# A change to a kernel

A Trainium2 kernel in raw Bass. Each change is traced through the code before it is run; then its result is given, and at the end why.

## The inputs

From the reference program:

~~~python
kernel_name = 'mk_adj_resnorm_d2_adj_512_10e2f9'
_drawn_inputs = setup_inputs
def setup_inputs(seed: int = 0):
    np.random.seed(seed)
    _w = jnp.asarray
    def _rec_inputs():
        import jax
        import jax.numpy as jnp
        _gk = jax.random.key(seed)
        x = -0.0005207 + 1.001 * jax.random.normal(jax.random.fold_in(_gk, 1), (16, 1024, 512), jnp.float32)
        _w = (1.0 + jnp.arange(1024, dtype=jnp.float32)) ** -0.5
        _w = _w / _w.mean()
        _pij = jnp.clip(0.015625 * _w[:, None] * _w[None, :], 0.0, 1.0)
        _a = jax.random.uniform(jax.random.fold_in(_gk, 2), (16, 1024, 1024)) < _pij
        _a = jnp.logical_or(_a, jnp.eye(1024, dtype=bool))
        _af = _a.astype(jnp.float32)
        adj = _af
        return x, adj
    x, adj = _rec_inputs()
    def _L0_gnn_setup():
        import jax, jax.numpy as jnp
        import numpy as np
        N = 4096
        F_IN = 512
        UNITS = 64
        HEADS = 8
        NEG_BIG = -10000000000.0
        key = jax.random.key(seed)
        ks = jax.random.split(key, 7)
        X = jax.random.normal(ks[0], (1, N, F_IN), dtype=jnp.float32)
        A = (jax.random.uniform(ks[1], (1, N, N)) < 0.008).astype(jnp.float32)
        A = jnp.maximum(A, jnp.eye(N, dtype=jnp.float32)[None])
        glorot = lambda k, shp: jax.random.uniform(k, shp, jnp.float32, -1.0, 1.0) * jnp.sqrt(6.0 / (shp[-2] + shp[-1]))
        W = glorot(ks[2], (HEADS, F_IN, UNITS))
        b = jnp.zeros((HEADS, UNITS), dtype=jnp.float32)
        a_self = glorot(ks[3], (HEADS, UNITS, 1))[..., 0]
        a_neigh = glorot(ks[4], (HEADS, UNITS, 1))[..., 0]
        return {'X': X, 'A': A, 'W': W, 'b': b, 'a_self': a_self, 'a_neigh': a_neigh}
    _L0_gnn_all = _L0_gnn_setup()
    _L0_gnn_in = {k: v for k, v in _L0_gnn_all.items() if k in ('W', 'b', 'a_self', 'a_neigh', )}
    del _L0_gnn_all
    def _L1_gnn_setup():
        import jax, jax.numpy as jnp
        import numpy as np
        EPS = 1e-06
        key = jax.random.key(seed)
        k1, k2, k3 = jax.random.split(key, 3)
        B, N, F, O = (8, 4096, 512, 512)
        x = jax.random.normal(k1, (B, N, F), dtype=jnp.float32)
        adj = jax.random.uniform(k2, (B, N, N), dtype=jnp.float32)
        W = jax.random.normal(k3, (O, 2 * F), dtype=jnp.float32) * (1.0 / np.sqrt(2 * F))
        return {'x': x, 'adj': adj, 'W': W}
    _L1_gnn_all = _L1_gnn_setup()
    _L1_gnn_in = {k: v for k, v in _L1_gnn_all.items() if k in ('W', )}
    del _L1_gnn_all
    return {
        "x": x,
        "adj": adj,
        "L0_gnn_W": _L0_gnn_in["W"],
        "L0_gnn_b": _L0_gnn_in["b"],
        "L0_gnn_a_self": _L0_gnn_in["a_self"],
        "L0_gnn_a_neigh": _L0_gnn_in["a_neigh"],
        "L1_gnn_W": _L1_gnn_in["W"],
    }
def setup_inputs(seed=0):
    import zlib
    import numpy as np
    out = dict(_drawn_inputs(seed))
    spreads = {'L0_gnn_b': (0.0, 0.1)}
    factors = {}
    for name, (base, spread) in spreads.items():
        noise = np.random.default_rng([zlib.crc32(name.encode()), seed]).standard_normal(out[name].shape)
        drawn = base * np.exp(spread * noise) if base else spread * noise
        out[name] = jnp.asarray(drawn.astype(out[name].dtype))
    for name, factor in factors.items():
        out[name] = (out[name] * factor).astype(out[name].dtype)
    return out
~~~

## The kernel

This version passes the check below. Parts that the changes do not touch are left out, as marked.

~~~python
from contextlib import ExitStack
import concourse.bass as bass
from concourse import mybir
F32 = mybir.dt.float32
F32R = mybir.dt.float32r
BF16 = mybir.dt.bfloat16
F16 = mybir.dt.float16
ALU = mybir.AluOpType
ACT = mybir.ActivationFunctionType
AX = mybir.AxisListType
P = 128
LN_EPS = 1e-5
DEG_EPS = 1e-6
SLOPE = 0.2
STEP = 2.0 ** 100
X1_SCALE = 2.0 ** 11
MASK_SLOTS = 6
STEP_SLOTS = 3
PARTS = 3
class Signal:
    def __init__(self, sem, per_batch):
        self.sem, self.per_batch = sem, per_batch
    def wait(self, engine, batch, count):
        assert 0 < count <= self.per_batch
        engine.wait_ge(self.sem, batch * self.per_batch + count)
def gat_sage_kernel(nc, x, adj, gat_w, gat_b, gat_self, gat_neigh, sage_w, out):
    B, N, D = x.shape
    H, _, U = gat_w.shape
    T = N // P
    KC = D // P
    HALF = T // 2
    U1 = U + 1
    HU = H * U
    SC = 2 * H
    BANK = 512
    TPB = BANK // P
    QPB = 3
    GROUPS = (T + QPB - 1) // QPB
    lower_by, made = {}, [0, 0]
    for h in range(H):
        for jt in range(T):
            by_pool = jt in (1, 4) or (jt == 6 and h < H - 1)
            made[by_pool] += 1
            lower_by[h, jt] = by_pool, made[by_pool]
    NDVE, NPOOL = made
    AGG_BANKS = ((0, 1, 2, 6), (7, 3, 0, 1))
    O1_BANKS = (4, 6)
    FIRST, SECOND = slice(0, HALF), slice(HALF, T)
    CHAIN = 5 + 4 * T
    with ExitStack() as ctx:
        def sb(name, shape, dt):
            return ctx.enter_context(nc.sbuf_tensor(name, shape, dt))
        def sem(name):
            return ctx.enter_context(nc.semaphore(name))
# ... lines 55 to 62 left out
        wah_wide = sb("wah_wide", [P, (KC - 1) * SC + P], F32R)
        wal_wide = sb("wal_wide", [P, (KC - 1) * SC + P], F32R)
        wah, wal = (w[:, 0:KC * SC].rearrange("p (c n) -> p c n", c=KC) for w in (wah_wide, wal_wide))
        w1h = sb("w1h", [P, 2 * KC, D], F32R)
        w1l = sb("w1l", [P, 2 * KC, D], F32R)
        xs = sb("xs", [P, T, D], F32)
        x1_parts = sb("x1_parts", [P, 2, T, D], F16)
        x1h, x1l = x1_parts[:, 0], x1_parts[:, 1]
        pool32 = x1_parts[:, :, :, :].rearrange("p k t d -> p (k t d)").bitcast(F32)
        def head_buffer(k):
            return pool32[:, k * 2 * T * U1:(k + 1) * 2 * T * U1].rearrange("p (k t u) -> p k t u", k=2, t=T)
        val32 = head_buffer(0)
        weighted = head_buffer(1).rearrange("p k t u -> p (k t u)").rearrange("p (t k u) -> p t k u", k=2, u=U1)
        feat = sb("feat", [P, T, H, U1], F32)
        trh = sb("trh", [P, KC, HALF * P], F32R)
        trl = sb("trl", [P, KC, HALF * P], F32R)
        adj_nat = sb("adj_nat", [P, 2, N], F32)
        adj_bf = sb("adj_bf", [P, 2, N], BF16)
        adj_t = sb("adj_t", [P, T, N], BF16)
        sc_row = sb("sc_row", [SC, N], F32)
        sc_hl = sb("sc_hl", [48, N], F32R)
        s_bc = sb("s_bc", [P, N], F32)
# ... lines 85 to 100 left out
        rden = sb("rden", [P, T, H], F32)
# ... lines 102 to 105 left out
        rs = sb("rs", [P, T], F32)
# ... lines 107 to 111 left out
        nb = sb("nb", [P, T], F32)
# ... lines 113 to 123 left out
        bank = [ctx.enter_context(nc.psum_tensor(f"bank{k}", [P, BANK], F32)) for k in range(6)]
        pair = ctx.enter_context(nc.psum_tensor("pair", [P, 2 * BANK], F32))
# ... lines 126 to 133 left out
        def signal(name, per_batch):
            return Signal(sem(name), per_batch)
# ... lines 136 to 161 left out
        val_f32 = signal("val_f32", 2 * H)
        val_p0 = signal("val_p0", H + 1)
        val_rest0 = signal("val_rest0", 2)
        val_rest = signal("val_rest", H - 1)
        val_p1 = signal("val_p1", H + 1)
        val_p2 = signal("val_p2", H + 1)
        sums_ps = signal("sums_ps", H * GROUPS)
        weighted_ok = signal("weighted_ok", H * GROUPS)
        head_ok = signal("head_ok", H - 1)
        last_head_ok = signal("last_head_ok", 1)
        deg_ps = signal("deg_ps", 1)
        deg_max = signal("deg_max", 1)
        rdeg_ok = signal("rdeg_ok", 1)
        rden_ok = signal("rden_ok", 1)
        ln0_norm = signal("ln0_norm", T)
        ln0_sum = signal("ln0_sum", T)
        ln0_mv = signal("ln0_mv", T)
        ln0_sd = signal("ln0_sd", T)
        ln0_nb = signal("ln0_nb", T)
        x1_ok = signal("x1_ok", T)
        x1_hi = signal("x1_hi", T)
        x1_lo = signal("x1_lo", T)
        agg_ps = signal("agg_ps", 2 * KC)
# ... lines 185 to 197 left out
        def rows(v):
            return v.rearrange("h u -> (h u)").partition_broadcast(P)
        def col(c):
            return slice(c * P, (c + 1) * P)
        N_CONST = 10
        turnstile = sem("turnstile")
        def stand(engine):
            engine.sem_inc(turnstile, 1)
        block = ctx.enter_context(nc.Block())
        @block.sync
        def _(sp):
            for c in range(KC):
                sp.dma_start(w_raw[:, c, :].rearrange("p (h u) -> p h u", h=H),
                             gat_w[:, col(c), :].rearrange("h p u -> p h u")).then_inc(w_in[0], 16)
            sp.dma_start(a_bc[:, 0, :], rows(gat_self)).then_inc(w_in[1], 16)
            sp.dma_start(a_bc[:, 1, :], rows(gat_neigh)).then_inc(w_in[1], 16)
# ... lines 214 to 217 left out
            def load_x(b, t):
                sp.dma_start(xs[:, t, :], x[b, t * P:(t + 1) * P, :]).then_inc(x_in[t].sem, 16)
            def load_adj(b, t):
                sp.dma_start(adj_nat[:, t % 2, :], adj[b, t * P:(t + 1) * P, :]).then_inc(a_in[t % 2], 16)
            def store_y(b, t):
                y_ok.wait(sp, b, t + 1)
                sp.dma_start(out[b, t * P:(t + 1) * P, :], y_out[:, t % 2, :]).then_inc(y_stored[t % 2], 16)
            def load_late_adj(b):
                for t in range(2, T):
                    adj_cast.wait(sp, b, t - 1)
                    load_adj(b, t)
# ... lines 229 to 248 left out
        def _(pool):
# ... lines 250 to 254 left out
            for base in (0, -32):
                pool.affine_select(out=pick32, in_=pick32, compare_op=ALU.not_equal, fill=1.0,
                                   base=base, pattern=[[-1, H]],
                                   channel_multiplier=1).then_inc(pool_const, 1)
                pool.wait_ge(pool_const, 3 if base == 0 else 4)
            pool.tensor_copy(pick[:], pick32).then_inc(consts, 1)
            pool.wait_ge(consts, 1)
# ... lines 262 to 269 left out
            def value_rest(b, h):
                val_f32.wait(pool, b, 2 * h + 2)
                val_p0.wait(pool, b, h + 2)
                pool.tensor_tensor(val32, val32, val[:, h % 2, 0], ALU.subtract).then_inc(val_rest.sem, 1)
            def add_branches(b, h):
                weighted_ok.wait(pool, b, (h + 1) * GROUPS)
                pool.tensor_tensor(feat[:, :, h, :], weighted[:, :, 0, :], weighted[:, :, 1, :],
                                   ALU.add).then_inc(head_ok.sem, 1)
            with pool.Fori(0, B) as b:
                for h in range(H):
                    for jt in range(T):
                        by_pool, _ = lower_by[h, jt]
                        if not by_pool:
                            continue
                        g = h * T + jt
                        mask1.wait(pool, b, g + 1)
                        pool.tensor_tensor(mask[:, 1, g % MASK_SLOTS], adj_t[:, jt, :],
                                           mask[:, 0, g % MASK_SLOTS],
                                           ALU.subtract).then_inc(mask2_pool.sem, 1)
                        if jt == 1 and h + 1 < H:
                            value_rest(b, h + 1)
                        if jt == 4 and h >= 1:
                            add_branches(b, h - 1)
                def norm(t):
                    if t >= 2:
                        ln0_sum.wait(pool, b, t - 1)
                    pool.tensor_tensor(z[:, t % 2].rearrange("p (h u) -> p h u", h=H), feat[:, t, :, 0:U],
                                       rden[:, t, :].unsqueeze(2).broadcast_to([P, H, U]),
                                       ALU.mult).then_inc(ln0_norm.sem, 1)
                def x1_low(t):
                    x1_hi.wait(pool, b, t + 1)
                    pool.tensor_tensor(x1l[:, t, :], xs[:, t, :], x1h[:, t, :], ALU.subtract).then_inc(x1_lo.sem, 1)
                rden_ok.wait(pool, b, 1)
                last_head_ok.wait(pool, b, 1)
                ln0_norm.wait(pool, b, 1)
                norm(1)
                norm(2)
                for t in range(T):
                    x1_low(t)
                    if t + 3 < T:
                        norm(t + 3)
        @block.scalar
        def _(act):
            def copy(o, i, s, scale=1.0):
                act.activation(o, i, ACT.Copy, scale=scale).then_inc(s, 1)
            for c in range(2 * KC):
                act.wait_ge(w1_ps, c + 1)
                copy(w1h[:, c, :], bank[c % 2][:], w1_hi)
            def value_p0(b, h, tiles=slice(0, T)):
                val_f32.wait(act, b, 2 * h + (1 if tiles.stop == HALF else 2))
                if h >= 2:
                    sums_ps.wait(act, b, (h - 1) * GROUPS)
                copy(val[:, h % 2, 0, :, tiles], val32[:, :, tiles], val_p0.sem)
            def value_p1(b, h, tiles=slice(0, T)):
                if h == 0:
                    val_rest0.wait(act, b, 1 if tiles.stop == HALF else 2)
                else:
                    val_rest.wait(act, b, h)
                copy(val[:, h % 2, 1, :, tiles], val32[:, :, tiles], val_p1.sem)
            with act.Fori(0, B) as b:
                def x_high(t):
                    xt_ps.wait(act, b, t + 1)
                    if t == HALF:
                        sc_ps.wait(act, b, 1)
                    if t >= HALF:
                        ft_ps.wait(act, b, t - HALF + 1)
                    copy(trh[:, :, col(t % HALF)], bank[t % 2][:].rearrange("p (k n) -> p k n", k=KC), xt_hi.sem)
                def cast_adj(t):
                    act.wait_ge(a_in[t % 2], b * (16 * T // 2) + 16 * (t // 2) + 16)
                    if t >= 2:
                        at_ps.wait(act, b, t - 1)
                    copy(adj_bf[:, t % 2], adj_nat[:, t % 2], adj_cast.sem)
                def score_rows(i):
                    sc_ps.wait(act, b, i + 1)
                    half = slice(i * HALF * P, (i + 1) * HALF * P)
                    copy(sc_row[:, half], bank[6][0:SC, :], sc_f32.sem)
                    copy(sc_hl[0:SC, half], bank[6][0:SC, :], sc_hi.sem)
                def self_scores(h):
                    sb_ps.wait(act, b, h + 1)
                    if h >= 1:
                        stepped.wait(act, b, h * T)
                    copy(s_bc[:], pair[:], sb_sb.sem)
                    sb_sb.wait(act, b, h + 1)
                def make_step(g):
                    h, jt = divmod(g, T)
                    if g >= STEP_SLOTS:
                        mask1.wait(act, b, g - STEP_SLOTS + 1)
                    act.activation(step[:, g % STEP_SLOTS], s_bc[:], ACT.Relu, scale=STEP,
                                   bias=n_step[:, jt, h:h + 1]).then_inc(stepped.sem, 1)
                def weight_exp(o, a, k):
                    weights_in.wait(act, b, 4)
                    act.activation(o, a[:], ACT.Exp, scale=k).then_inc(weights.sem, 1)
                cast_adj(0)
                cast_adj(1)
# ... lines 364 to 379 left out
                weight_exp(key_w[:, 0], dn, 1.0)
                weight_exp(key_w[:, 1], dn, SLOPE)
                value_p0(b, 0, FIRST)
                weight_exp(qry_w[:, 0], ts_lo, 1.0 - SLOPE)
                weight_exp(qry_w[:, 1], ts_hi, SLOPE - 1.0)
                self_scores(0)
                value_p1(b, 0, FIRST)
                make_step(0)
                make_step(1)
                value_p0(b, 0, SECOND)
                make_step(2)
                value_p1(b, 0, SECOND)
                for h in range(H):
                    if h >= 1:
                        self_scores(h)
                    for jt in range(T):
                        g = h * T + jt
                        if g >= 3:
                            make_step(g)
                        if jt == 3 and h + 1 < H:
                            value_p0(b, h + 1)
                        if jt == 5 and h + 1 < H:
                            value_p1(b, h + 1)
                def x1_high(t):
                    ln0_nb.wait(act, b, t + 1)
                    act.activation(xs[:, t, :], xs[:, t, :], ACT.Identity, bias=nb[:, t:t + 1],
                                   scale=rs[:, t:t + 1]).then_inc(x1_ok.sem, 1)
                    x1_ok.wait(act, b, t + 1)
                    copy(x1h[:, t, :], xs[:, t, :], x1_hi.sem)
                def x1t_high(t):
                    x1t_ps.wait(act, b, t + 1)
                    if t >= 1:
                        o1_ps.wait(act, b, t)
                    copy(x1t_h[:], bank[5][:].rearrange("p (k n) -> p k n", k=KC), x1t_hi.sem)
                for t in range(T):
                    ln0_mv.wait(act, b, t + 1)
                    act.activation(sd[:, t:t + 1], mv[:, t, 1:2], ACT.Sqrt, bias=eps[:, 0:1],
                                   scale=1.0 / X1_SCALE ** 2).then_inc(ln0_sd.sem, 1)
                    x1_high(t)
                    if t == 3:
                        x1t_high(0)
                def agg_high(half):
                    for f in range(KC):
                        agg_ps.wait(act, b, half * KC + f + 1)
                        copy(trh[:, f, :], bank[AGG_BANKS[half][f]][:], aggt_hi.sem)
                def by_degree(t):
                    if t == 0:
                        rdeg_ok.wait(act, b, 1)
                    o2_ps.wait(act, b, t + 1)
                    if t >= 2:
                        o_sum.wait(act, b, t - 1)
                    copy(o2s[:, t % 2], bank[2][:], o2_sb.sem, rdeg[:, t:t + 1])
                def ln1_root(t):
                    ln1_mv.wait(act, b, t + 1)
                    act.activation(sd1[:, t % 2:t % 2 + 1], mv1[:, t % 2, 1:2], ACT.Sqrt,
                                   bias=eps[:, 1:2]).then_inc(ln1_sd.sem, 1)
                agg_high(0)
                x1t_high(1)
# ... lines 438 to 447 left out
        def _(dve):
# ... lines 449 to 455 left out
            for c in range(KC):
                for k in range(2):
                    dve.tensor_tensor(prod[:, 0], w_raw[:, c, :], a_bc[:, k, :], ALU.mult).then_inc(wa_step, 1)
                    dve.wait_ge(wa_step, n + 1)
                    dve.tensor_reduce(wa32[:, c, k * H:(k + 1) * H], prod[:, 0].rearrange("p (h u) -> p h u", h=H),
                                      AX.X, ALU.add).then_inc(wa_step, 1)
                    dve.wait_ge(wa_step, n + 2)
                    n += 2
# ... lines 464 to 467 left out
            for c in range(2 * KC):
                dve.wait_ge(w1_hi, c + 1)
                dve.tensor_tensor(w1l[:, c, :], bank[c % 2][:], w1h[:, c, :].bitcast(F32),
                                  ALU.subtract).then_inc(w1_lo, 1)
            def value_f32(b, h, tiles):
                if h >= 1:
                    val_p2.wait(dve, b, h + 1)
                dve.tensor_tensor(val32[:, :, tiles], feat[:, tiles, h, :].unsqueeze(1).broadcast_to([P, 2, HALF, U1]),
                                  key_w[:, :, tiles, h:h + 1].to_broadcast([P, 2, HALF, U1]),
                                  ALU.mult).then_inc(val_f32.sem, 1)
            def value_rest0(b, tiles):
                count = 1 if tiles.stop == HALF else 2
                val_p0.wait(dve, b, count)
                val_f32.wait(dve, b, count)
                dve.tensor_tensor(val32[:, :, tiles], val32[:, :, tiles], val[:, 0, 0, :, tiles],
                                  ALU.subtract).then_inc(val_rest0.sem, 1)
            def value_p2(b, h, tiles=slice(0, T)):
                if h == 0:
                    val_rest0.wait(dve, b, 1 if tiles.stop == HALF else 2)
                val_p1.wait(dve, b, 1 if tiles.stop == HALF else h + 2)
                dve.tensor_tensor(val[:, h % 2, 2, :, tiles], val32[:, :, tiles], val[:, h % 2, 1, :, tiles],
                                  ALU.subtract).then_inc(val_p2.sem, 1)
            def weigh_sums(b, h):
                if h >= 1:
                    head_ok.wait(dve, b, h)
                for k in range(GROUPS):
                    q0, q1 = k * QPB, min(T, (k + 1) * QPB)
                    sums_ps.wait(dve, b, h * GROUPS + k + 1)
                    dve.tensor_tensor(
                        weighted[:, q0:q1], bank[3 * (h % 2) + k][:, 0:(q1 - q0) * 2 * U1].rearrange(
                            "p (q k u) -> p q k u", k=2, u=U1),
                        qry_w[:, :, q0:q1, h:h + 1].rearrange("p k q o -> p q k o").to_broadcast(
                            [P, q1 - q0, 2, U1]), ALU.mult).then_inc(weighted_ok.sem, 1)
            dve.wait_ge(w_in[2], 16)
            with dve.Fori(0, B) as b:
                steps = [0]
                def link(ins):
                    ins.then_inc(chain.sem, 1)
                    steps[0] += 1
                def linked():
                    chain.wait(dve, b, steps[0])
                link(dve.memset(feat[:, :, :, U:U1], 1.0))
                def x_low(t):
                    xt_hi.wait(dve, b, t + 1)
                    c = t % HALF
                    dve.tensor_tensor(trl[:, :, col(c)], bank[t % 2][:].rearrange("p (k n) -> p k n", k=KC),
                                      trh[:, :, col(c)].bitcast(F32), ALU.subtract).then_inc(xt_lo.sem, 1)
                def adj_rows(t):
                    at_ps.wait(dve, b, t + 1)
                    dve.tensor_copy(adj_t[:, :, col(t)],
                                    bank[2 + t % 2][:].bitcast(BF16).rearrange("p (k n) -> p k n", k=T)).then_inc(
                        at_sb.sem, 1)
                def score_low(i):
                    half = slice(i * HALF * P, (i + 1) * HALF * P)
                    sc_hi.wait(dve, b, i + 1)
                    dve.tensor_tensor(sc_hl[32:32 + SC, half], bank[6][0:SC, :],
                                      sc_hl[0:SC, half].bitcast(F32), ALU.subtract).then_inc(sc_lo.sem, 1)
                def feature_rows(t):
                    ft_ps.wait(dve, b, t + 1)
                    dve.tensor_tensor(feat[:, t, :, 0:U], bank[4 + t % 2][:].rearrange("p (h u) -> p h u", h=H),
                                      bias_bc[:].rearrange("p (h u) -> p h u", h=H), ALU.add).then_inc(ft_sb.sem, 1)
                adj_rows(0)
                x_low(0)
# ... lines 531 to 573 left out
                at_sb.wait(dve, b, T)
                ft_sb.wait(dve, b, HALF)
                weights.wait(dve, b, 2)
                value_f32(b, 0, FIRST)
                feature_rows(6)
                value_rest0(b, FIRST)
                def mask_upper(g):
                    h, jt = divmod(g, T)
                    stepped.wait(dve, b, g + 1)
                    if g >= MASK_SLOTS:
                        h0, j0 = divmod(g - MASK_SLOTS, T)
                        if j0 == T - 1:
                            sums_ps.wait(dve, b, (h0 + 1) * GROUPS)
                        else:
                            mask_used.wait(dve, b, h0 * (T - 1) + j0 + 1)
                    dve.tensor_tensor(mask[:, 0, g % MASK_SLOTS], step[:, g % STEP_SLOTS], adj_t[:, jt, :],
                                      ALU.min).then_inc(mask1.sem, 1)
                def mask_lower(g):
                    h, jt = divmod(g, T)
                    if not lower_by[h, jt][0]:
                        mask1.wait(dve, b, g + 1)
                        dve.tensor_tensor(mask[:, 1, g % MASK_SLOTS], adj_t[:, jt, :], mask[:, 0, g % MASK_SLOTS],
                                          ALU.subtract).then_inc(mask2_dve.sem, 1)
                mask_upper(0)
                value_p2(b, 0, FIRST)
                mask_lower(0)
                feature_rows(7)
                mask_upper(1)
                ft_sb.wait(dve, b, T)
                value_f32(b, 0, SECOND)
                mask_upper(2)
                value_rest0(b, SECOND)
                mask_lower(2)
                value_p2(b, 0, SECOND)
                for g in range(3, H * T):
                    h, jt = divmod(g, T)
                    mask_upper(g)
                    if g >= 4:
                        mask_lower(g - 1)
                    if jt == (0 if h else 3) and h + 1 < H:
                        value_f32(b, h + 1, FIRST)
                        value_f32(b, h + 1, SECOND)
                    if jt == 2 and h >= 1:
                        weigh_sums(b, h - 1)
                    if jt == 6 and h + 1 < H:
                        value_p2(b, h + 1)
                mask_lower(H * T - 1)
                head_ok.wait(dve, b, H - 1)
                link(dve.reciprocal(rden[:, :, 0:H - 1].unsqueeze(3), feat[:, :, 0:H - 1, U:U1]))
                weigh_sums(b, H - 1)
                weighted_ok.wait(dve, b, H * GROUPS)
                dve.tensor_tensor(feat[:, :, H - 1, :], weighted[:, :, 0, :], weighted[:, :, 1, :],
                                  ALU.add).then_inc(last_head_ok.sem, 1)
                last_head_ok.wait(dve, b, 1)
                dve.reciprocal(rden[:, :, H - 1:H].unsqueeze(3), feat[:, :, H - 1:H, U:U1]).then_inc(rden_ok.sem, 1)
                linked()
                rden_ok.wait(dve, b, 1)
                dve.tensor_tensor(z[:, 0].rearrange("p (h u) -> p h u", h=H), feat[:, 0, :, 0:U],
                                  rden[:, 0, :].unsqueeze(2).broadcast_to([P, H, U]),
                                  ALU.mult).then_inc(ln0_norm.sem, 1)
                def ln0_stats(t):
                    ln0_norm.wait(dve, b, t + 1)
                    dve.scalar_tensor_tensor(out=xs[:, t, :], in0=z[:, t % 2], scalar=0.0, in1=xs[:, t, :],
                                             op0=ALU.max, op1=ALU.add).then_inc(ln0_sum.sem, 1)
                    ln0_sum.wait(dve, b, t + 1)
                    link(dve.bn_stats(stats[:, t % 2], xs[:, t, :]))
                    linked()
                    stand(dve)
                    dve.bn_aggr(mv[:, t, :], stats[:, t % 2]).then_inc(ln0_mv.sem, 1)
                def ln0_factors(t):
                    ln0_sd.wait(dve, b, t + 1)
                    link(dve.reciprocal(rs[:, t:t + 1], sd[:, t:t + 1]))
                    linked()
                    dve.scalar_tensor_tensor(out=nb[:, t:t + 1], in0=mv[:, t, 0:1], scalar=-1.0, in1=rs[:, t:t + 1],
                                             op0=ALU.mult, op1=ALU.mult).then_inc(ln0_nb.sem, 1)
                def x1t_low(t):
                    x1t_hi.wait(dve, b, t + 1)
                    dve.tensor_tensor(x1t_l[:], bank[5][:].rearrange("p (k n) -> p k n", k=KC),
                                      x1t_h[:].bitcast(F32), ALU.subtract).then_inc(x1t_lo.sem, 1)
                for t in range(T):
                    ln0_stats(t)
                    ln0_factors(t)
                    if t == 0:
                        deg_ps.wait(dve, b, 1)
                        dve.tensor_scalar(degc[:], bank[7][:, 0:T], DEG_EPS, None, ALU.max).then_inc(deg_max.sem, 1)
                        deg_max.wait(dve, b, 1)
                        dve.reciprocal(rdeg[:], degc[:]).then_inc(rdeg_ok.sem, 1)
                    if t == 4:
                        x1t_low(0)
                def ln1(t):
                    s = t % 2
                    if t >= 2:
                        y_ok.wait(dve, b, t - 1)
                    o2_sb.wait(dve, b, t + 1)
                    dve.tensor_tensor(z[:, s], bank[O1_BANKS[s]][:], o2s[:, s], ALU.add).then_inc(o_sum.sem, 1)
                    o_sum.wait(dve, b, t + 1)
                    dve.scalar_tensor_tensor(out=z[:, s], in0=z[:, s], scalar=0.0, in1=xs[:, t, :],
                                             op0=ALU.max, op1=ALU.add).then_inc(res_ok.sem, 1)
                    res_ok.wait(dve, b, t + 1)
                    link(dve.bn_stats(stats[:, s], z[:, s]))
                    linked()
                    stand(dve)
                    dve.bn_aggr(mv1[:, s], stats[:, s]).then_inc(ln1_mv.sem, 1)
                def ln1_end(t):
                    s = t % 2
                    ln1_sd.wait(dve, b, t + 1)
                    link(dve.reciprocal(rs1[:, s:s + 1], sd1[:, s:s + 1]))
                    linked()
                    dve.wait_ge(y_stored[s], b * (16 * T // 2) + 16 * (t // 2) + 16)
                    dve.tensor_scalar(y_out[:, s], z[:, s], mv1[:, s, 0:1], rs1[:, s:s + 1],
                                      ALU.subtract, ALU.mult).then_inc(y_ok.sem, 1)
                def agg_low(half):
                    for f in range(KC):
                        aggt_hi.wait(dve, b, half * KC + f + 1)
                        dve.tensor_tensor(trl[:, f, :], bank[AGG_BANKS[half][f]][:], trh[:, f, :].bitcast(F32),
                                          ALU.subtract).then_inc(aggt_lo.sem, 1)
# ... lines 690 to 702 left out
        def _(pe):
            def mm(o, l, r, start, stop):
                return pe.matmul(o, l, r, start=start, stop=stop, skip_group_check=True)
            pe.wait_ge(consts, 1)
            pe.wait_ge(w_in[3], 16)
            for f in range(2 * KC):
                if f >= 2:
                    pe.wait_ge(w1_lo, f - 1)
                for c in range(KC):
                    ins = pe.transpose(bank[f % 2][:, col(c)], sage_raw[:, c, f * P:(f + 1) * P], ident[:])
                ins.then_inc(w1_ps, 1)
            pe.wait_ge(w1_lo, 2 * KC)
            pe.wait_ge(w_ready, 4)
            pe.wait_ge(consts, N_CONST)
            def split_product(o, lh, ll, rh, rl, first=True, last=True):
                n = len(lh)
                for k in range(n):
                    for i, (a, c) in enumerate(((lh[k], rh[k]), (lh[k], rl[k]), (ll[k], rh[k]))):
                        ins = mm(o, a, c, first and k == 0 and i == 0, last and k == n - 1 and i == 2)
                return ins
            with pe.Fori(0, B) as b:
                def features(t):
                    xt_lo.wait(pe, b, t + 1)
                    if t >= 2:
                        ft_sb.wait(pe, b, t - 1)
                    c = t % HALF
                    split_product(bank[4 + t % 2][:], [trh[:, k, col(c)] for k in range(KC)],
                                  [trl[:, k, col(c)] for k in range(KC)], [w0h[:, k, :] for k in range(KC)],
                                  [w0l[:, k, :] for k in range(KC)]).then_inc(ft_ps.sem, 1)
                def scores(i):
                    xt_lo.wait(pe, b, (i + 1) * HALF)
                    if i == 1:
                        sc_f32.wait(pe, b, 1)
                        sc_lo.wait(pe, b, 1)
                    split_product(bank[6][:], [wah_wide[:, k * SC:k * SC + P] for k in range(KC)],
                                  [wal_wide[:, k * SC:k * SC + P] for k in range(KC)],
                                  [trh[:, k, :] for k in range(KC)],
                                  [trl[:, k, :] for k in range(KC)]).then_inc(sc_ps.sem, 1)
                def turn_x(t):
                    x_in[t].wait(pe, b, 16)
                    if t >= 2:
                        xt_lo.wait(pe, b, t - 1)
                    for k in range(KC):
                        ins = pe.transpose(bank[t % 2][:, col(k)], xs[:, t, col(k)], ident[:])
                    ins.then_inc(xt_ps.sem, 1)
                def turn_adj(t):
                    adj_cast.wait(pe, b, t + 1)
                    if t >= 2:
                        at_sb.wait(pe, b, t - 1)
                    for jt in range(T):
                        ins = pe.transpose(bank[2 + t % 2][:].bitcast(BF16)[:, col(jt)], adj_bf[:, t % 2, col(jt)],
                                           ident_bf[:])
                    ins.then_inc(at_ps.sem, 1)
                turn_adj(0)
                turn_x(0)
# ... lines 758 to 778 left out
                for t in range(T):
                    ins = pe.transpose(bank[7][:, t * SC:(t + 1) * SC], sc_row[:, col(t)], ident[0:SC, 0:SC])
                ins.then_inc(nat_ps.sem, 1)
                turn_adj(5)
                turn_adj(6)
                diag_ok.wait(pe, b, 1)
                sc_lo.wait(pe, b, 2)
                mm(bank[6][:, 0:SC], ones16[:], diag16[:], True, True).then_inc(max_ps.sem, 1)
                turn_adj(7)
                features(6)
                def broadcast(h):
                    if h == 0:
                        nat_sb.wait(pe, b, 1)
                        weights_in.wait(pe, b, 4)
                    else:
                        sb_sb.wait(pe, b, h)
                    for i in range(2):
                        ins = mm(bank[6 + i], pick[:, h:h + 1].to_broadcast([48, P]),
                                 sc_hl[:, i * BANK:(i + 1) * BANK], True, True)
                    ins.then_inc(sb_ps.sem, 1)
                broadcast(0)
                features(7)
                for h in range(H):
                    val_p2.wait(pe, b, h + 2 if h else 1)
                    if h >= 2:
                        weighted_ok.wait(pe, b, (h - 1) * GROUPS)
                    for jt in range(T):
                        g = h * T + jt
                        if h == 0 and jt == HALF:
                            val_p2.wait(pe, b, 2)
                        by_pool, count = lower_by[h, jt]
                        (mask2_pool if by_pool else mask2_dve).wait(pe, b, count)
                        mask1.wait(pe, b, g + 1)
                        for q in range(T):
# ... lines 813 to 821 left out
                            if jt == T - 1 and (i == QPB - 1 or q == T - 1):
                                ins.then_inc(sums_ps.sem, 1)
                        if jt < T - 1:
                            ins.then_inc(mask_used.sem, 1)
                        if jt == 1 and h + 1 < H:
                            broadcast(h + 1)
                    if h == H - 1:
                        sb_sb.wait(pe, b, H)
                        for q in range(T):
                            for jt in range(T):
                                ins = mm(bank[7][:, q:q + 1], adj_t[:, jt, col(q)], ones_bf[:], jt == 0, jt == T - 1)
                        ins.then_inc(deg_ps.sem, 1)
                def aggregate(half, f, jt):
                    for i, r in enumerate((x1h, x1l)):
                        ins = mm(bank[AGG_BANKS[half][f]][:], r[:, jt, col(f)],
                                 adj_t[:, jt, half * HALF * P:(half + 1) * HALF * P],
                                 jt == 0 and i == 0, jt == T - 1 and i == 1)
                    if jt == T - 1:
                        ins.then_inc(agg_ps.sem, 1)
                def turn_x1(t):
                    if t >= 1:
                        x1t_lo.wait(pe, b, t)
                    for k in range(KC):
                        ins = pe.transpose(bank[5][:, col(k)], xs[:, t, col(k)], ident[:])
                    ins.then_inc(x1t_ps.sem, 1)
                def own(t):
                    x1t_lo.wait(pe, b, t + 1)
                    if t >= 2:
                        o_sum.wait(pe, b, t - 1)
                    split_product(bank[O1_BANKS[t % 2]][:], [x1t_h[:, k, :] for k in range(KC)],
                                  [x1t_l[:, k, :] for k in range(KC)], [w1h[:, k, :] for k in range(KC)],
                                  [w1l[:, k, :] for k in range(KC)]).then_inc(o1_ps.sem, 1)
                def neighbours(t):
                    aggt_lo.wait(pe, b, (t // HALF + 1) * KC)
                    if t >= 1:
                        o2_sb.wait(pe, b, t)
                    c = t % HALF
                    split_product(bank[2][:], [trh[:, k, col(c)] for k in range(KC)],
                                  [trl[:, k, col(c)] for k in range(KC)], [w1h[:, KC + k, :] for k in range(KC)],
                                  [w1l[:, KC + k, :] for k in range(KC)]).then_inc(o2_ps.sem, 1)
                for jt in range(T):
                    x1_lo.wait(pe, b, jt + 1)
                    for f in range(KC):
                        aggregate(0, f, jt)
                    if jt == 0:
                        deg_max.wait(pe, b, 1)
                    for f in range(2):
                        aggregate(1, f, jt)
                    if jt == 1:
                        turn_x1(0)
                    if jt == 4:
                        own(0)
                turn_x1(1)
                for t in range(T):
                    if t < 2:
                        aggt_lo.wait(pe, b, t + 1)
                        for jt in range(T):
                            aggregate(1, 2 + t, jt)
                    neighbours(t)
                    if t + 1 < T:
                        own(t + 1)
                    if t + 2 < T:
                        turn_x1(t + 2)
                res_ok.wait(pe, b, T)
_INS = ["x", "adj", "L0_gnn_W", "L0_gnn_b", "L0_gnn_a_self", "L0_gnn_a_neigh", "L1_gnn_W"]
def kernel(**inputs):
    import numpy as _np
# ... lines 889 to 893 left out
    for name in _INS:
        a = _np.ascontiguousarray(inputs[name])
        arrays[f"in_{name}_dram"] = a
        args.append(nc.dram_tensor(f"in_{name}_dram", a.shape, _mybir.dt.from_np(a.dtype), kind="ExternalInput").ap())
    out = nc.dram_tensor("out_0_dram", inputs["x"].shape, _mybir.dt.float32, kind="ExternalOutput").ap()
# ... lines 899 to 902 left out
~~~

## The check

Each version is built for the chip and then run in the instruction-level simulator with its race detector on. The run must end, and the outputs must be finite and agree with the reference within bounds. A version can fail by a data race, a semaphore race, a deadlock, NaN or inf, wrong values, a read of memory that it has not written, or a refusal by the build. The simulator fills memory that was never written with NaN and refuses most reads of bytes that still belong to an earlier tile. The race detector takes semaphore waits and drains, with what follows from them, as order. Queue order serves between TensorE's matmuls and transposes, except in the row-tile case below; on another engine it does not order a compute instruction's write after an earlier compute instruction's read, whatever the distance. It also counts as data races, when nothing orders them, two engines on one PSUM bank and 32-partition quadrant, reads included; two matmuls from different row tiles of one tiling mode into one bank and quadrant; and two Pool instructions in which different Q7 cores both read or both write the same 16 partitions, the cores being counted from each operand's start partition. A wait on an engine's compute instruction covers its earlier compute instructions. Most reads of SBUF or PSUM bytes last written under another tensor's name are refused, padding included.

## Change 1, to the kernel above

~~~diff
--- before.py
+++ after.py
@@ -39,7 +39,7 @@
     lower_by, made = {}, [0, 0]
     for h in range(H):
         for jt in range(T):
-            by_pool = jt in (1, 4) or (jt == 6 and h < H - 1)
+            by_pool = jt in ((2, 4, 6) if h == 0 else (1, 4) if h == H - 1 else (1, 4, 6))
             made[by_pool] += 1
             lower_by[h, jt] = by_pool, made[by_pool]
     NDVE, NPOOL = made
@@ -168,11 +168,11 @@
         sums_ps = signal("sums_ps", H * GROUPS)
         weighted_ok = signal("weighted_ok", H * GROUPS)
         head_ok = signal("head_ok", H - 1)
-        last_head_ok = signal("last_head_ok", 1)
+        last_head_ok = signal("last_head_ok", 2)
         deg_ps = signal("deg_ps", 1)
         deg_max = signal("deg_max", 1)
         rdeg_ok = signal("rdeg_ok", 1)
-        rden_ok = signal("rden_ok", 1)
+        rden_ok = signal("rden_ok", 2)
         ln0_norm = signal("ln0_norm", T)
         ln0_sum = signal("ln0_sum", T)
         ln0_mv = signal("ln0_mv", T)
@@ -286,7 +286,7 @@
                         pool.tensor_tensor(mask[:, 1, g % MASK_SLOTS], adj_t[:, jt, :],
                                            mask[:, 0, g % MASK_SLOTS],
                                            ALU.subtract).then_inc(mask2_pool.sem, 1)
-                        if jt == 1 and h + 1 < H:
+                        if jt == (1 if h else 4) and h + 1 < H:
                             value_rest(b, h + 1)
                         if jt == 4 and h >= 1:
                             add_branches(b, h - 1)
@@ -297,7 +297,7 @@
                                        rden[:, t, :].unsqueeze(2).broadcast_to([P, H, U]),
                                        ALU.mult).then_inc(ln0_norm.sem, 1)
                 def x1_low(t):
-                    x1_hi.wait(pool, b, t + 1)
+                    x1_ok.wait(pool, b, t + 1)
                     pool.tensor_tensor(x1l[:, t, :], xs[:, t, :], x1h[:, t, :], ALU.subtract).then_inc(x1_lo.sem, 1)
                 rden_ok.wait(pool, b, 1)
                 last_head_ok.wait(pool, b, 1)
@@ -306,6 +306,9 @@
                 norm(2)
                 for t in range(T):
                     x1_low(t)
+                    if t == 0:
+                        rden_ok.wait(pool, b, 2)
+                        last_head_ok.wait(pool, b, 2)
                     if t + 3 < T:
                         norm(t + 3)
         @block.scalar
@@ -386,26 +389,28 @@
                 value_p1(b, 0, FIRST)
                 make_step(0)
                 make_step(1)
+                make_step(2)
                 value_p0(b, 0, SECOND)
-                make_step(2)
+                make_step(3)
                 value_p1(b, 0, SECOND)
                 for h in range(H):
                     if h >= 1:
                         self_scores(h)
                     for jt in range(T):
                         g = h * T + jt
-                        if g >= 3:
+                        if g >= 4:
                             make_step(g)
-                        if jt == 3 and h + 1 < H:
+                        if jt == (3 if h else 5) and h + 1 < H:
                             value_p0(b, h + 1)
-                        if jt == 5 and h + 1 < H:
+                        if jt == (5 if h else 7) and h + 1 < H:
                             value_p1(b, h + 1)
-                def x1_high(t):
+                def x1_parts_of(t):
                     ln0_nb.wait(act, b, t + 1)
+                    act.activation(x1h[:, t, :], xs[:, t, :], ACT.Identity, bias=nb[:, t:t + 1],
+                                   scale=rs[:, t:t + 1]).then_inc(x1_hi.sem, 1)
+                    x1_hi.wait(act, b, t + 1)
                     act.activation(xs[:, t, :], xs[:, t, :], ACT.Identity, bias=nb[:, t:t + 1],
                                    scale=rs[:, t:t + 1]).then_inc(x1_ok.sem, 1)
-                    x1_ok.wait(act, b, t + 1)
-                    copy(x1h[:, t, :], xs[:, t, :], x1_hi.sem)
                 def x1t_high(t):
                     x1t_ps.wait(act, b, t + 1)
                     if t >= 1:
@@ -415,7 +420,7 @@
                     ln0_mv.wait(act, b, t + 1)
                     act.activation(sd[:, t:t + 1], mv[:, t, 1:2], ACT.Sqrt, bias=eps[:, 0:1],
                                    scale=1.0 / X1_SCALE ** 2).then_inc(ln0_sd.sem, 1)
-                    x1_high(t)
+                    x1_parts_of(t)
                     if t == 3:
                         x1t_high(0)
                 def agg_high(half):
@@ -487,10 +492,10 @@
                 val_p1.wait(dve, b, 1 if tiles.stop == HALF else h + 2)
                 dve.tensor_tensor(val[:, h % 2, 2, :, tiles], val32[:, :, tiles], val[:, h % 2, 1, :, tiles],
                                   ALU.subtract).then_inc(val_p2.sem, 1)
-            def weigh_sums(b, h):
+            def weigh_sums(b, h, groups=range(GROUPS)):
                 if h >= 1:
                     head_ok.wait(dve, b, h)
-                for k in range(GROUPS):
+                for k in groups:
                     q0, q1 = k * QPB, min(T, (k + 1) * QPB)
                     sums_ps.wait(dve, b, h * GROUPS + k + 1)
                     dve.tensor_tensor(
@@ -597,35 +602,43 @@
                 mask_upper(0)
                 value_p2(b, 0, FIRST)
                 mask_lower(0)
+                mask_upper(1)
+                mask_lower(1)
                 feature_rows(7)
-                mask_upper(1)
+                mask_upper(2)
                 ft_sb.wait(dve, b, T)
                 value_f32(b, 0, SECOND)
-                mask_upper(2)
+                mask_upper(3)
                 value_rest0(b, SECOND)
-                mask_lower(2)
+                mask_lower(3)
                 value_p2(b, 0, SECOND)
-                for g in range(3, H * T):
+                def lower_at_once(g):
+                    return g < T or g % T == T - 1
+                for g in range(4, H * T):
                     h, jt = divmod(g, T)
                     mask_upper(g)
-                    if g >= 4:
+                    if not lower_at_once(g - 1):
                         mask_lower(g - 1)
-                    if jt == (0 if h else 3) and h + 1 < H:
+                    if lower_at_once(g):
+                        mask_lower(g)
+                    if jt == (0 if h else 4) and h + 1 < H:
                         value_f32(b, h + 1, FIRST)
                         value_f32(b, h + 1, SECOND)
                     if jt == 2 and h >= 1:
                         weigh_sums(b, h - 1)
-                    if jt == 6 and h + 1 < H:
+                    if jt == (6 if h else 7) and h + 1 < H:
                         value_p2(b, h + 1)
-                mask_lower(H * T - 1)
                 head_ok.wait(dve, b, H - 1)
                 link(dve.reciprocal(rden[:, :, 0:H - 1].unsqueeze(3), feat[:, :, 0:H - 1, U:U1]))
-                weigh_sums(b, H - 1)
-                weighted_ok.wait(dve, b, H * GROUPS)
-                dve.tensor_tensor(feat[:, :, H - 1, :], weighted[:, :, 0, :], weighted[:, :, 1, :],
-                                  ALU.add).then_inc(last_head_ok.sem, 1)
-                last_head_ok.wait(dve, b, 1)
-                dve.reciprocal(rden[:, :, H - 1:H].unsqueeze(3), feat[:, :, H - 1:H, U:U1]).then_inc(rden_ok.sem, 1)
+                def last_head_rows(i, tiles):
+                    weighted_ok.wait(dve, b, (H - 1) * GROUPS + (1 if i == 0 else GROUPS))
+                    dve.tensor_tensor(feat[:, tiles, H - 1, :], weighted[:, tiles, 0, :], weighted[:, tiles, 1, :],
+                                      ALU.add).then_inc(last_head_ok.sem, 1)
+                    last_head_ok.wait(dve, b, i + 1)
+                    dve.reciprocal(rden[:, tiles, H - 1:H].unsqueeze(3),
+                                   feat[:, tiles, H - 1:H, U:U1]).then_inc(rden_ok.sem, 1)
+                weigh_sums(b, H - 1, (0,))
+                last_head_rows(0, slice(0, QPB))
                 linked()
                 rden_ok.wait(dve, b, 1)
                 dve.tensor_tensor(z[:, 0].rearrange("p (h u) -> p h u", h=H), feat[:, 0, :, 0:U],
@@ -652,12 +665,16 @@
                                       x1t_h[:].bitcast(F32), ALU.subtract).then_inc(x1t_lo.sem, 1)
                 for t in range(T):
                     ln0_stats(t)
+                    if t < 2:
+                        weigh_sums(b, H - 1, (1 + t,))
                     ln0_factors(t)
                     if t == 0:
                         deg_ps.wait(dve, b, 1)
                         dve.tensor_scalar(degc[:], bank[7][:, 0:T], DEG_EPS, None, ALU.max).then_inc(deg_max.sem, 1)
                         deg_max.wait(dve, b, 1)
                         dve.reciprocal(rdeg[:], degc[:]).then_inc(rdeg_ok.sem, 1)
+                    if t == 1:
+                        last_head_rows(1, slice(QPB, T))
                     if t == 4:
                         x1t_low(0)
                 def ln1(t):
@@ -831,12 +848,12 @@
                             for jt in range(T):
                                 ins = mm(bank[7][:, q:q + 1], adj_t[:, jt, col(q)], ones_bf[:], jt == 0, jt == T - 1)
                         ins.then_inc(deg_ps.sem, 1)
-                def aggregate(half, f, jt):
-                    for i, r in enumerate((x1h, x1l)):
-                        ins = mm(bank[AGG_BANKS[half][f]][:], r[:, jt, col(f)],
-                                 adj_t[:, jt, half * HALF * P:(half + 1) * HALF * P],
-                                 jt == 0 and i == 0, jt == T - 1 and i == 1)
-                    if jt == T - 1:
+                def aggregate(half, f, jt, part):
+                    r = (x1h, x1l)[part]
+                    ins = mm(bank[AGG_BANKS[half][f]][:], r[:, jt, col(f)],
+                             adj_t[:, jt, half * HALF * P:(half + 1) * HALF * P],
+                             jt == 0 and part == 0, jt == T - 1 and part == 1)
+                    if jt == T - 1 and part == 1:
                         ins.then_inc(agg_ps.sem, 1)
                 def turn_x1(t):
                     if t >= 1:
@@ -860,14 +877,16 @@
                                   [trl[:, k, col(c)] for k in range(KC)], [w1h[:, KC + k, :] for k in range(KC)],
                                   [w1l[:, KC + k, :] for k in range(KC)]).then_inc(o2_ps.sem, 1)
                 for jt in range(T):
-                    x1_lo.wait(pe, b, jt + 1)
-                    for f in range(KC):
-                        aggregate(0, f, jt)
-                    if jt == 0:
-                        deg_max.wait(pe, b, 1)
-                    for f in range(2):
-                        aggregate(1, f, jt)
+                    for part, ready in enumerate((x1_hi, x1_lo)):
+                        ready.wait(pe, b, jt + 1)
+                        for f in range(KC):
+                            aggregate(0, f, jt, part)
+                        if jt == 0 and part == 0:
+                            deg_max.wait(pe, b, 1)
+                        for f in range(2):
+                            aggregate(1, f, jt, part)
                     if jt == 1:
+                        weighted_ok.wait(pe, b, H * GROUPS)
                         turn_x1(0)
                     if jt == 4:
                         own(0)
@@ -876,7 +895,8 @@
                     if t < 2:
                         aggt_lo.wait(pe, b, t + 1)
                         for jt in range(T):
-                            aggregate(1, 2 + t, jt)
+                            for part in range(2):
+                                aggregate(1, 2 + t, jt, part)
                     neighbours(t)
                     if t + 1 < T:
                         own(t + 1)
~~~

### Trace

1. Hunks in order, with B=16, T=8, H=8, HALF=4, KC=4, U=64, U1=65, GROUPS=3.
   - `by_pool`: head 0 becomes (2,4,6), heads 1 to 6 (1,4,6), head 7 (1,4); touches `mask[:,1]`, `mask2_pool`, `mask2_dve`.
   - `last_head_ok` and `rden_ok`: 2 per batch.
   - Pool: `value_rest(1)` moves from jt 1 to jt 4; `x1_low` waits on `x1_ok`; the second `rden_ok`/`last_head_ok` waits follow `x1_low(0)`.
   - ACT: `make_step(2)` and `make_step(3)` move up, value copies in head 0 move to jt 5 and 7, `x1h` is written straight from `xs` before the in-place `xs` write.
   - DVE: masks reordered, `lower_at_once`, `value_f32` at jt 4 and `value_p2` at jt 7 in head 0, last head split into groups 0, 1, 2 and two `last_head_rows`.
   - PE: `aggregate` split by part; `weighted_ok` wait before `turn_x1(0)`.

2. Are the mask counts right? Pool lowers are 3*7+2=23 and DVE lowers 41, as before. DVE issues lower 0, 1, then 3 (2 is Pool's), 5, 7. At g=8, `lower_at_once(7)` is true, so nothing repeats; at g=9 lower 8 is issued. At g=15, lower 14 is Pool's and lower 15 goes at once. At g=63, lower 62 (head 7, jt 6, DVE) and lower 63 both go. Every g appears once in ascending order, matching the `made` counts PE waits for.

3. Can head 0 deadlock? ACT `make_step(3)` waits mask1>=1 and sits after `value_p0(SECOND)`, which waits val_f32>=2. DVE issues `value_f32(b, 0, SECOND)` before `mask_upper(3)`, whose need is stepped>=4. `value_rest0(SECOND)` needs val_p0 2, already ahead of step 3 on ACT. `value_p2(SECOND)` needs val_p1 2, which needs val_rest0 2. No cycle there.

4. Head 1's values: DVE g=4 issues `value_f32(1)` after val_p2>=2, giving val_f32 4. ACT `value_p0(1)` follows make_step(5), which needs mask1>=3. Pool `value_rest(1)` after g=4 needs val_p0>=3, so it proceeds. ACT `value_p1(1)` follows make_step(7), mask1>=5, and needs val_rest 1. DVE `mask_upper(6)` and `mask_upper(7)` need mask_used 1 and 2, given by PE with lowers 0 and 1. DVE `value_p2(1)` needs val_p1 3. For g=8, mask_used 3 needs Pool's lower 2, which waits only for mask1>=3. That chain drains.

5. Mask slot reuse: `mask_upper(g)` overwrites slot g%6 after `mask_used` (or `sums_ps`), and PE had waited for both mask1 and the lower count before reading. The Pool or DVE reader of the old upper mask is thus ordered too. `step` slots stay guarded by mask1>=g-2.

6. The new ACT order: `x1h` gets Identity(scale, bias) of `xs`, then `x1_hi.wait(act, b, t + 1)`, then `xs` is overwritten in place. The read precedes the write through that wait. F16 SBUF output is what the former copy also wrote. Pool's `x1_low` waiting on `x1_ok` covers the earlier `x1_hi` instruction of ACT. PE takes the high part on `x1_hi` alone and reads no `xs` there.

7. PSUM in the tail: head 7 sums lie in banks 3, 4, 5. PE writes bank 3 in `aggregate(1, 1, 0, 0)` only after `deg_max.wait(pe, b, 1)`, which DVE issues after group 0. Bank 5 is written by `turn_x1(0)` after `weighted_ok.wait(pe, b, H * GROUPS)`, and bank 4 by `own(0)` later still. Half 0 uses banks 0, 1, 2, 6, free of head 7's sums. The PSUM rule of the Trainium skill, two engines apart by bank and quadrant, is kept here.

8. Counts of the split last head: group 0 gives weighted_ok 22 and `last_head_rows(0)` waits 21+1=22, over tiles 0 to 2. Pool norm(1) and norm(2) use only tiles 1 and 2. norm(3) comes after rden_ok 2. DVE ln0_stats(3) needs ln0_norm 4, which needs `last_head_rows(1)` at t=1, issued earlier. `rden[:, :, 0:H-1]` precedes the rden_ok instruction on DVE. No deadlock, and the tile slices agree in shape: [P,3,1,1] and [P,5,1,1].

9. Who else owns the bytes of `weighted` now that it lives longer? `x1_parts` is F16 [P,2,8,512], 16384 bytes per partition. `x1h` is bytes 0 to 8192; `x1l` starts at 8192, and `x1l[:,0]` is 8192 to 9216. `head_buffer(k)` takes floats k*1040 to (k+1)*1040, as 2*8*65=1040. `val32` is bytes 0 to 4160 and `weighted` is 4160 to 8320. So `weighted` passes the end of `x1h` by 128 bytes. In (t k u) order, tile 7, k=1 is floats 975 to 1040 of the buffer, bytes 8060 to 8320. Its last 32 floats lie on `x1l[:,0,0:64]`.

10. ACT's `x1h` writes: tiles 0 to 3 are bytes 0 to 4096, inside dead `val32` only. Tile 4 (4096 to 5120) touches `weighted`, but it needs ln0_nb 5, which DVE gives after `last_head_rows(1)`. Those close.

11. Pool's `x1_low(0)` writes `x1l[:, 0, :]`. Is it ordered after group 2? Pool path: rden_ok 1, last_head_ok 1, ln0_norm 1, norm(1), norm(2) with ln0_sum 1, then x1_ok>=1. That increment comes from ACT after ln0_nb 1, which DVE issues in `ln0_factors(0)`. Before it DVE had issued groups 0 and 1 only. Group 2 is `weigh_sums(b, H - 1, (1 + t,))` at t=1, after `ln0_stats(1)`. The waits `rden_ok.wait(pool, b, 2)` and `last_head_ok.wait(pool, b, 2)` stand after `x1_low(0)`, so they do not help.

12. Is the opposite order enforced? DVE before group 2 waits head_ok 7, sums_ps 24, ln0_norm 2, ln0_sum 2 and its chain. ln0_norm 2 comes from Pool norm(1), ahead of `x1_low(0)`. No wait by DVE on `x1_lo` precedes group 2 or `last_head_rows(1)`. So Pool's write to bytes 8192 to 8320 is unordered with DVE's write of `weighted[:, 6:8]`, and with DVE's read of it in `last_head_rows(1, slice(3, 8))`. In the old code all of that came before rden_ok 1, which Pool waited for.

13. Consequence: depending on timing, either head 7 of tile 7 sums corrupted F16 bits, or `x1l` tile 0 holds `weighted` floats when PE reads it. The race exists on every schedule from batch 0.

14. Weighing: mask order, value hand-over, PSUM and counters all close. The overlap of the last 128 bytes of `weighted` with `x1l[:,0]` is ordered by nothing printed. The left-out lines hold none of the tail's statements between these waits. No deadlock stands before it, and a race report is met ahead of any comparison of values. The forecast is a data race in SBUF between Pool `x1_low(0)` and DVE's group 2 work.

Verdict before the run: it fails with a data race (chance of passing: 4 in 100).

### Result

The version failed with a data race.

~~~text
RaceCondition: Single-core race (core 0)
WRITE(x1_parts) without proper synchronization with prior op WRITE(x1_parts) which is Pool instruction #60, but this WRITE is only synchronized with Pool instructions through #58.
Prior Instruction I-511 :  PL TensorTensor wait:S[x1_ok]>=R[Pool_tmp_504] out=[dt.float16@x1_parts_set+4096:[[8192, 128], [1, 512]]] in=[dt.float32@xs_set:[[4096, 128], [1, 512]], dt.float16@x1_parts_set:[[8192, 128], [1, 512]]] op=AluOpType.subtract  update:S[x1_lo]++1
Current Instruction I-2091 : DVE TensorTensor wait:S[sums_ps]>=R[DVE_tmp_2088] out=[dt.float32@x1_parts_set+1820:[[4096, 128], [1, 260]]] in=[dt.float32@bank5_set:[[512, 128], [1, 260]], dt.float32@qry_w_set+55:[[128, 128], [8, 2], [64, 2], [0, 65]]] op=AluOpType.mult  update:S[weighted_ok]++1
~~~

## Trying a fix

Steps 9, 11 and 12 found this fault. Pool I-511 is `x1_low(0)`, writing from fp16 element 4096, byte 8192; DVE I-2091 is group 2, writing 260 floats from 1820, bytes 7280 to 8320. Pool's second pair of waits must precede `x1_low(0)`.

~~~diff
--- before.py
+++ after.py
@@ -305,9 +305,8 @@
                 norm(1)
                 norm(2)
+                rden_ok.wait(pool, b, 2)
+                last_head_ok.wait(pool, b, 2)
                 for t in range(T):
                     x1_low(t)
-                    if t == 0:
-                        rden_ok.wait(pool, b, 2)
-                        last_head_ok.wait(pool, b, 2)
                     if t + 3 < T:
                         norm(t + 3)
~~~

The second `rden_ok` count follows group 2 and the add that reads `weighted`, so `x1_low(0)` lands after both. The new risk is a cycle: DVE reaches that count with `ln0_norm` 2, from `norm(1)` ahead of the waits, and `ln0_sd` 2 from ACT, which needs neither `x1_lo` nor PE's aggregation. No count changes. A second race in the reordered tail, hidden by the first, is the main remaining doubt. Chance of passing: 88 in 100.

The patched version passed the check.

The run confirms that the reported race is gone and that the earlier waits bring no deadlock and no second fault in the simulator; the patched version was not run on a chip. The patch cures the fault. It gives up the overlap of `x1_low(0)`, and of PE's low-part products for tile 0, with DVE's group 2 and `last_head_rows(1, slice(QPB, T))`. The rest of the change stands.

## Why change 1 failed

By the check's rule, two engines' accesses to the same SBUF bytes, of which at least one is a write, need an order that follows from semaphore waits or drains. Before the change, the whole last head preceded `rden_ok` 1, which Pool awaited.

The Trainium skill's architecture page calls unsynchronised concurrent access a real hazard. On a chip, Pool's write between DVE's write and read, or DVE's write over `x1l[:, 0]` before PE reads it, spoils data; a Pool write after DVE's read does not.

The trace in hindsight. The forecast before the first run was right. Steps 9, 11 and 12 decided it, and their numbers hold on recount. Step 13 is too strong in naming only two outcomes: if Pool writes after DVE's read of `weighted`, no value is spoilt, though the race remains. The message names only the write against write pair. The add's read of `weighted` in `last_head_rows(1, slice(QPB, T))` was not reported, and the moved waits order that too, since the second `last_head_ok` count comes from that add. The patched version passes with the mask order and the banks as the change left them, which settles the doubts on deadlock, mask counts and banks for the simulator.

To carry over. When a change splits a stage so that another engine starts before its last part, compute the byte range of each aliased view, including any spill past the half it seems to occupy, and check that waits order the last use of that range through one view against the first write into it through the other.
